# A change to a kernel

A Trainium2 kernel in Tile. Each change is traced through the code before it is run; then its result is given, and at the end why.

## The kernel

This version passes the check below. Parts that the changes do not touch are left out, as marked.

~~~python
import math
from contextlib import ExitStack
import numpy as np
import concourse.bass as bass
import concourse.bacc as bacc
import concourse.tile as tile
from concourse import mybir
from concourse.bass_utils import run_bass_kernel_spmd
from concourse.masks import make_identity
from concourse._compat import with_exitstack
F32 = mybir.dt.float32
I32 = mybir.dt.int32
# ... lines 13 to 18 left out
P = 128
T = 256
H = 16
D = 8
BT = 4
BLK = BT * P
E0, FF = 8, 512
E1 = 15
HID = 384
EPS = 1e-5
NEG = -1e30
ROWS = ("b_v0", "b_c", "gamma", "beta", "b_v3", "b_proj", "b_router", "b_r2")
def head_of(m, j):
    return 8 * (m // 2) + 2 * j + m % 2
PERM = np.array([D * head_of(m, j) + d for m in range(4) for j in range(4) for d in range(D)])
def tables(nb):
    f = np.float32
    p = np.arange(P)
    inner = p % 32
    t = {}
    freqs = (f(1.0) / f(10000.0) ** (np.arange(0, D, 2, dtype=f) / f(D))).astype(f)
    ang = np.arange(T, dtype=f)[:, None] * freqs[None, :]
    pair = (p % D) // 2
    t["cos"] = np.cos(ang).astype(f)[:, pair].T
    t["sin"] = np.sin(ang).astype(f)[:, pair].T * np.where(p % 2 == 0, f(-1), f(1))[:, None]
    ang2 = np.arange(nb, dtype=f)[:, None] * freqs[None, :]
    which, sign = (p % D) % (D // 2), np.where(p % D < D // 2, f(1), f(-1))
    t["turn"] = (np.cos(ang2).astype(f)[:, which] + np.sin(ang2).astype(f)[:, which] * sign).T
    shift = np.stack([-((inner == 2 * m) | (inner == 2 * m + 1)).astype(f) for m in range(4)], 1)
    own = {"shift": np.repeat(shift[:, :, None], P, 2)}
    place = np.stack([((inner == 8 + 2 * m) | (inner == 9 + 2 * m)).astype(f) for m in range(4)], 1)
    keys = np.arange(T, dtype=f)
    own["shift3"] = shift[:, :, None] + place[:, :, None] * keys
    m, j = np.meshgrid(np.arange(4), np.arange(4), indexing="ij")
    slope = (0.5 ** (head_of(m, j) + 1.0) * math.sqrt(D)).astype(f)
    hi = (slope.view(np.uint32) + np.uint32(0x800) & np.uint32(0xFFFFF000)).view(f)
    fixed = np.zeros((4, 32), f)
    fixed[:, 8:16:2] = hi.T
    fixed[:, 9:16:2] = (slope - hi).T
    own["fixed"] = np.broadcast_to(np.tile(fixed.reshape(1, 1, P), (1, 2, 1)), (P, 2, P))
    own["slopes"] = np.broadcast_to(fixed.reshape(P, 1), (P, P))
    t["later"] = np.where(p[None, :] > p[:, None], f(NEG), f(0))
    t["laterT"] = t["later"].T
    t["upper"] = (p[:, None] < p[None, :]).astype(f)
    t["pick8"] = np.broadcast_to(np.arange(E0, 0, -1, dtype=f), (P, E0))
    t["pick15"] = np.broadcast_to(np.arange(E1, 0, -1, dtype=f), (P, E1))
    at, n = {}, 0
    for k, v in t.items():
        at[k] = (n, n + v.shape[1])
        n += v.shape[1]
    return np.ascontiguousarray(np.concatenate(list(t.values()), 1), dtype=f), at, own
@with_exitstack
def four_layers(ctx: ExitStack, tc: tile.TileContext, a: dict, out: bass.AP, at: dict):
    nc = tc.nc
    V, S, G, PE = nc.vector, nc.scalar, nc.gpsimd, nc.tensor
    N = a["x"].shape[0]
    NT = N // P
    NBLK = N // BLK
    CAP = max(math.ceil(N * 2 * 1.25 / E0), 1)
    const = ctx.enter_context(tc.tile_pool(name="const", bufs=1))
    wts = ctx.enter_context(tc.tile_pool(name="wts", bufs=1))
    work = ctx.enter_context(tc.tile_pool(name="work", bufs=2))
    small = ctx.enter_context(tc.tile_pool(name="small", bufs=3))
# ... lines 82 to 90 stand in the diff
            xb[i], a["x"][i * BLK : (i + 1) * BLK, :].rearrange("(t p) d -> p t d", p=P)
        )
    def load(name, shape=None, src=None, dtype=F32, tag=None):
        src = a[name] if src is None else src
        t = wts.tile(list(shape or src.shape), dtype, tag=tag or name, name=name)
        nc.sync.dma_start(t, src)
        return t
    for i in range(NBLK):
        load_x(i)
    tab = load("tables")
    def c(name):
        return tab[:, at[name][0] : at[name][1]]
    cols = load("cols")
    rows_w = a["rows"].shape[1]
    rows = load("rows", (P, rows_w), a["rows"].partition_broadcast(P))
    row = {}
    n = 0
    for name in ROWS:
        w = {"b_router": E1, "b_r2": E0}.get(name, P)
        row[name] = rows[:, n : n + w]
        n += w
    def load_moe(l):
        w1 = load(f"W1_{l}", (P, E0, FF), a[f"W1_{l}"].rearrange("e d f -> d e f"), tag="moe1")
        w2 = load(
            f"W2_{l}", (P, E0, FF // P, P), a[f"W2_{l}"].rearrange("e (c p) d -> p e c d", p=P), tag="moe2"
        )
        return w1, w2
    wr0 = load("Wr_0")
    wa0 = load("attn_0")
    moe = {0: load_moe(0)}
    wbc = load("bc_1")
    wr1 = load("router_1")
    sw = load("shared_1")
    ew1 = load("eW1", (P, E1, P), a["eW1"].rearrange("e d h -> d e h"))
    ew2 = load("eW2", (P, E1, P), a["eW2"].rearrange("e h d -> h e d"))
    eb1 = load("eb1")
    eb2 = load("eb2")
    wa2 = load("attn_2")
    wr2 = load("Wr_2")
    b1_2 = load("b1_2")
    b2_2 = load("b2_2")
    wa3 = load("attn_3")
    wproj = load("proj_3")
    ident = const.tile([P, P], F32, tag="ident", name="ident")
# ... lines 135 to 142 stand in the diff
        G.memset(t, 0.0)
        for k in range(2):
            G.memset(t[:, :, :, 32 * k + D : 32 * k + D + 1], 1.0)
        vaug.append(t)
    maxs = []
    for i in range(2):
        t = const.tile([P, 2, P], F32, tag=f"maxs{i}", name=f"maxs{i}")
        nc.sync.dma_start(t, a["fixed"])
        maxs.append(t)
    def rounded(name):
        raw = work.tile(list(a[name].shape), F32, tag="e", bufs=4, name=f"{name}_raw")
        nc.sync.dma_start(raw, a[name])
        t = const.tile(list(a[name].shape), F32R, tag=name, name=name)
        G.tensor_copy(t, raw)
        return t
    shift, shift3, slopes = rounded("shift"), rounded("shift3"), rounded("slopes")
    half = {}
# ... lines 160 to 165 stand in the diff
        for i, src in enumerate(srcs):
            st = small.tile([P, BT, 6], F32, tag="bnst", name=f"bnst_{name}_{i}")
# ... lines 168 to 177 stand in the diff
                k = i * BT + t
                V.tensor_scalar(
# ... lines 180 to 195 stand in the diff
            return small.tile([P, n, ne], F32, tag=tag, bufs=2 if tag == "cur" else 1, name=f"{tag}_{nm}")
        def thin(tag):
            return small.tile([P, n], F32, tag=tag, bufs=2, name=f"{tag}_{nm}")
        def over(x):
            return x.unsqueeze(2).to_broadcast([P, n, ne])
        def along(x):
            return x.unsqueeze(1).to_broadcast([P, n, ne])
        lg = wide("lg")
        if bias is None:
            V.tensor_copy(lg, logits)
        else:
            V.tensor_tensor(lg, logits, along(bias), ALU.add)
        mx = thin("mx")
        V.tensor_reduce(mx, lg, AX.X, ALU.max)
        V.tensor_tensor(lg, lg, over(mx), ALU.subtract)
        S.activation(lg, lg, AF.Exp)
        sm = thin("sm")
        V.tensor_reduce(sm, lg, AX.X, ALU.add)
        rs = thin("rs")
        V.reciprocal(rs, sm)
        pr = wide("pr")
        V.tensor_tensor(pr, lg, over(rs), ALU.mult)
        cur, sel = pr, None
        for i in range(k):
            mx = thin("mx")
            V.tensor_reduce(mx, cur, AX.X, ALU.max)
            key = wide("lg")
            V.tensor_tensor(key, cur, over(mx), ALU.is_equal)
            V.tensor_tensor(key, key, along(pick), ALU.mult)
            mk = thin("mk")
            V.tensor_reduce(mk, key, AX.X, ALU.max)
            hot = wide("hot")
            V.tensor_tensor(hot, key, over(mk), ALU.is_equal)
            if i < k - 1:
                nxt = wide("cur")
                V.scalar_tensor_tensor(nxt, hot, -2.0, cur, ALU.mult, ALU.add)
                cur = nxt
            if sel is None:
                sel = wide("sel")
                V.tensor_copy(sel, hot)
            else:
                V.tensor_tensor(sel, sel, hot, ALU.add)
        V.tensor_tensor(gates, pr, sel, ALU.mult)
    def capacity(g):
        def wide(name):
            return work.tile([P, E0, NT], F32, tag="e", bufs=4, name=name)
        def over(x):
            return x.unsqueeze(2).to_broadcast([P, E0, NT])
# ... lines 244 to 250 stand in the diff
        V.memset(thr, 0)
        cmp = wide("cap_cmp")
        for bit in range(29, -1, -1):
            cand = small.tile([P, E0], I32, tag="cap_cand", name=f"cand{bit}")
            V.tensor_scalar(cand, thr, 1 << bit, None, ALU.bitwise_or)
            V.tensor_tensor(cmp, g, over(cand.bitcast(F32)), ALU.is_ge)
            tot = total(cmp, f"b{bit}")
# ... lines 258 to 263 stand in the diff
        V.tensor_tensor(cmp, g, tf, ALU.is_equal)
# ... lines 265 to 271 stand in the diff
        V.memset(keep[:, :, 0:1], 0.0)
        run = wide("cap_run")
        runf = run.rearrange("p e t -> p (e t)")
        V.tensor_tensor_scan(
# ... lines 276 to 282 stand in the diff
        V.tensor_tensor(run, run, cmp, ALU.mult)
        V.tensor_tensor(run, run, above, ALU.add)
        V.tensor_tensor(g, g, run, ALU.mult)
    def spread(l, i, src, name, inner):
# ... lines 287 to 297 stand in the diff
        return work.tile([P, 2, BLK], F32R, tag=f"half{s}", bufs=1, name=f"half{s}_{l}_{i}")
    def queries_keys(l, i):
# ... lines 300 to 350 stand in the diff
            dst = va[:, :, :, 32 * k : 32 * k + D]
            if l == 2:
                V.tensor_copy(dst, src)
# ... lines 354 to 377 stand in the diff
                    s1 = two_banks(f"s1_{nm}_{m}{u}")
                    for q in range(2):
                        for jj in range(2):
                            st = slice(32 * (2 * u + jj), 32 * (2 * u + jj) + 32)
                            lo = q * P if causal else q * T
                            w = P if causal and q == 0 else T
                            PE.matmul(
                                s1[:, jj, lo : lo + w],
                                qx[st, m, q * P : (q + 1) * P],
                                kx[st, m, : w],
                                start=not causal or q == 0, stop=not causal,
                            )
                    if causal:
                        for jj in range(2):
                            st = slice(32 * (2 * u + jj), 32 * (2 * u + jj) + 32)
                            for lo, w in ((0, P), (P, T)):
                                PE.matmul(
                                    s1[:, jj, lo : lo + w], slopes[st, :], shift3[st, m, 0:w],
                                    start=False, stop=False,
                                )
                        for jj in range(2):
                            hide_later(s1[:, jj, :], "later")
                        for q, (lo, hi) in enumerate(((0, P), (P, P + T))):
                            V.tensor_reduce(mraw[:, m, 2 * u : 2 * u + 2, q], s1[:, :, lo:hi], AX.X, ALU.max)
                    else:
                        V.tensor_reduce(
# ... lines 404 to 424 stand in the diff
                        lo, hi = k * T, w if k else T
                        for jj in range(2):
                            st = slice(32 * (2 * u + jj), 32 * (2 * u + jj) + 32)
                            PE.matmul(
                                s2[:, jj, lo:hi], kx[st, m, k * P : (k + 1) * P],
                                qx[st, m, T - (hi - lo) : T],
                                start=k == 0, stop=False,
                            )
                    for jj in range(2):
                        st = slice(32 * (2 * u + jj), 32 * (2 * u + jj) + 32)
                        if causal:
                            for k in range(2):
                                lo, hi = k * T, w if k else T
                                PE.matmul(
                                    s2[:, jj, lo:hi], shift3[st, m, k * P : (k + 1) * P],
                                    top[st, T - (hi - lo) :], start=False, stop=False,
                                )
                            hide_later(s2[:, jj, :], "laterT")
                        else:
                            PE.matmul(
                                s2[:, jj, :].rearrange("p (k q) -> p k q", k=2), shift[st, m, :],
                                top[st, :].unsqueeze(1).to_broadcast([32, 2, T]), start=False, stop=True,
# ... lines 447 to 466 stand in the diff
                        tr[:, (2 * q + half) * P : (2 * q + half + 1) * P],
                        avs[:, half * T + q * P : half * T + (q + 1) * P], ident,
                    )
            t4 = tr.rearrange("p (g s r) -> p g s r", s=2, r=16)
            rc = small.tile([P, 16, 2, 1], F32, tag="rc", name=f"rc_{nm}")
            V.reciprocal(rc, t4[:, :, :, D : D + 1])
            y = work.tile([P, 2, P], F32, tag="y", name=f"y_{nm}")
            V.tensor_tensor(
                y.rearrange("p q (g s d) -> p (q g) s d", s=2, d=D), t4[:, :, :, 0:D],
                rc.to_broadcast([P, 16, 2, D]), ALU.mult,
            )
            xs = xb[i][:, 2 * bb : 2 * bb + 2, :]
# ... lines 479 to 497 stand in the diff
                xb[i][:, t, :], po[:, t * P : (t + 1) * P], gate(t), xb[i][:, t, :], ALU.mult, ALU.add
            )
    def experts(l, i, w1, w2, bias, gate):
# ... lines 501 to 526 stand in the diff
            PE.transpose(tr[:ne, t * P : (t + 1) * P], g[:, t, :], ident)
        gT = work.tile([ne, BLK], F32, tag="gT", bufs=1, name=f"gT{l}_{i}")
        V.tensor_copy(gT, tr[:ne, :])
        return gT
    def add_rows(i, po):
# ... lines 532 to 551 stand in the diff
    V.reciprocal(lam[:, 0:1], lam[:, 0:1])
    V.tensor_scalar(lam[:, 1:2], lam[:, 0:1], -1.0, 1.0, ALU.mult, ALU.add)
    V.tensor_tensor(lam[:, 2:3], lam[:, 1:2], cols[:, 7:8], ALU.mult)
    decay = const.tile([P, BLK], F32, tag="decay", name="decay")
# ... lines 556 to 668 stand in the diff
def layout(i):
    cat, asc = np.concatenate, np.ascontiguousarray
    nb = i["L0_attn_x"].shape[0]
    swap = np.arange(P) ^ 1
    w, b = i["L0_attn_W_qkv"], i["L0_attn_b_qkv"]
    q, k, v = w[:P][PERM], w[P : 2 * P][PERM], w[2 * P :]
    bq, bk, bv = b[:P][PERM], b[P : 2 * P][PERM], b[2 * P :]
    w3, b3 = i["L3_attn_W_attn"], i["L3_attn_b_attn"]
    a = {
# ... lines 678 to 680 left out
        "cols": np.stack(
# ... lines 682 to 684 left out
        "rows": cat(
# ... lines 686 to 695 left out
        "eW1": i["L1_ffn_eW1"],
        "eW2": i["L1_ffn_eW2"],
# ... lines 698 to 702 left out
        "b1_2": i["L2_ffn_b1"].reshape(E0 * FF // P, P).T,
        "W2_2": i["L2_ffn_W2"],
        "b2_2": i["L2_ffn_b2"],
        "attn_3": cat([w3[:, :P][:, PERM], w3[:, P : 2 * P][:, PERM], w3[:, 2 * P :]], 1),
        "proj_3": i["L3_attn_W_proj"],
        "ffn_3": cat(
            [i["L3_ffn_w_gate"].T, i["L3_ffn_w_up"].T,
             i["L3_ffn_w_down"].T.reshape(HID // P, P, P).transpose(1, 0, 2).reshape(P, HID)], 1,
# ... lines 711 to 713 left out
def kernel(**inputs):
    inputs = {n: np.asarray(x) for n, x in inputs.items()}
# ... lines 716 to 718 left out
    for name, x in layout(inputs).items():
        arrays[f"in_{name}"] = x
        args[name] = nc.dram_tensor(f"in_{name}", x.shape, mybir.dt.from_np(x.dtype), kind="ExternalInput").ap()
# ... lines 722 to 726 left out
~~~

## The check

Each version is built for the chip and then run in the instruction-level simulator with its race detector on. The run must end, and the outputs must be finite and agree with the reference within bounds. A version can fail by a data race, a semaphore race, a deadlock, NaN or inf, wrong values, a read of memory that it has not written, or a refusal by the build. The simulator fills memory that was never written with NaN and refuses most reads of bytes that still belong to an earlier tile. Tile gives a tile its slot at its first write; tiles of one tag take their slots in the order in which the code first writes them, while other ready work may be reordered; a deadlock over slots is found when the kernel is built. The race detector takes semaphore waits and drains, with what follows from them, as order. Queue order serves between TensorE's matmuls and transposes, except in the row-tile case below; on another engine it does not order a compute instruction's write after an earlier compute instruction's read, whatever the distance. It also counts as data races, when nothing orders them, two engines on one PSUM bank and 32-partition quadrant, reads included; two matmuls from different row tiles of one tiling mode into one bank and quadrant; and two Pool instructions in which different Q7 cores both read or both write the same 16 partitions, the cores being counted from each operand's start partition. A wait on an engine's compute instruction covers its earlier compute instructions. Most reads of SBUF or PSUM bytes last written under another tensor's name are refused, padding included.

## Change 1, to the kernel above

~~~diff
--- before.py
+++ after.py
@@ -82,9 +82,13 @@
     ps = ctx.enter_context(tc.tile_pool(name="ps", bufs=1, space=PSUM))
     dram = ctx.enter_context(tc.tile_pool(name="dram", bufs=2, space=bass.MemoryType.DRAM))
     def two_banks(name):
-        return ps.tile([P, 2, BLK], F32, tag="s", bufs=3, name=name)
-    def one_bank(name):
-        return ps.tile([P, BLK], F32, tag="o", bufs=2, name=name)
+        return ps.tile([P, 2, BLK], F32, tag="s", bufs=2, name=name)
+    def one_bank(name, tag="ph", bufs=2):
+        return ps.tile([P, BLK], F32, tag=tag, bufs=bufs, name=name)
+    def av_bank(name):
+        return one_bank(name, "av", 1)
+    def po_bank(name):
+        return one_bank(name, "po", 1)
     xb = [const.tile([P, BT, P], F32, tag=f"x{i}", name=f"x{i}") for i in range(NBLK)]
     def load_x(i):
         nc.sync.dma_start(
@@ -135,8 +139,6 @@
     make_identity(nc, ident)
     ones = const.tile([P, P], F32, tag="ones", name="ones")
     V.memset(ones, 1.0)
-    eps = const.tile([P, 1], F32, tag="eps", name="eps")
-    V.memset(eps, EPS)
     vaug = []
     for i in range(2):
         t = const.tile([P, BT, H // 2, 48], F32, tag=f"vaug{i}", name=f"vaug{i}")
@@ -160,6 +162,19 @@
     for name, src in (("ident", ident), ("later", c("later")), ("laterT", c("laterT"))):
         half[name] = const.tile([P, P], BF16, tag=f"{name}16", name=f"{name}16")
         G.tensor_copy(half[name], src)
+    def inverse_root(var, n, name):
+        def thin(tag, dtype=F32):
+            return small.tile([P, n], dtype, tag=tag, bufs=2, name=f"{tag}_{name}")
+        ve, half, y, t = thin("nv"), thin("nh", I32), thin("ny"), thin("nt")
+        V.tensor_scalar(ve, var, EPS, None, ALU.add)
+        V.tensor_scalar(half, ve.bitcast(I32), 1, None, ALU.logical_shift_right)
+        V.tensor_scalar(y.bitcast(I32), half, -1.0, float(0x5F3759DF), ALU.mult, ALU.add)
+        for _ in range(3):
+            V.tensor_tensor(t, y, y, ALU.mult)
+            V.tensor_tensor(t, t, ve, ALU.mult)
+            V.tensor_scalar(t, t, -0.5, 1.5, ALU.mult, ALU.add)
+            V.tensor_tensor(y, y, t, ALU.mult)
+        return y
     def normalize(srcs, dst_of, name):
         n = len(srcs) * BT
         mv = small.tile([P, n, 2], F32, tag="mv", name=f"mv_{name}")
@@ -168,10 +183,7 @@
             for t in range(BT):
                 V.bn_stats(st[:, t, :], src[:, t, :])
                 V.bn_aggr(mv[:, i * BT + t, :], st[:, t, :])
-        sd = small.tile([P, n], F32, tag="sd", name=f"sd_{name}")
-        S.activation(sd, mv[:, :, 1], AF.Sqrt, bias=eps)
-        rs = small.tile([P, n], F32, tag="rstd", name=f"rstd_{name}")
-        V.reciprocal(rs, sd)
+        rs = inverse_root(mv[:, :, 1], n, name)
         for i, src in enumerate(srcs):
             dst = dst_of(i)
             for t in range(BT):
@@ -180,16 +192,15 @@
                     dst[:, t, :], src[:, t, :], mv[:, k, 0:1], rs[:, k : k + 1], ALU.subtract, ALU.mult
                 )
     xn, xT = {}, {}
-    def pre_norm(l, blks):
-        for i in blks:
-            xn[i] = work.tile([P, BT, P], F32, tag="xn", bufs=4, name=f"xn{l}_{i}")
-        normalize([xb[i] for i in blks], lambda k: xn[blks[k]], f"{l}_{blks[0]}")
-        for i in blks:
-            tr = one_bank(f"trx{l}_{i}")
-            for t in range(BT):
-                PE.transpose(tr[:, t * P : (t + 1) * P], xn[i][:, t, :], ident)
-            xT[i] = work.tile([P, BLK], F32, tag="xT", bufs=8, name=f"xT{l}_{i}")
-            S.copy(xT[i], tr)
+    def pre_norm(l, i):
+        xn[i] = work.tile([P, BT, P], F32, tag="xn", bufs=2, name=f"xn{l}_{i}")
+        normalize([xb[i]], lambda k: xn[i], f"{l}_{i}")
+        tr = one_bank(f"trx{l}_{i}")
+        for t in range(BT):
+            PE.transpose(tr[:, t * P : (t + 1) * P], xn[i][:, t, :], ident)
+        tag, bufs = ("xT", NBLK) if l % 2 == 0 else ("xTo", 2)
+        xT[l, i] = work.tile([P, BLK], F32, tag=tag, bufs=bufs, name=f"xT{l}_{i}")
+        S.copy(xT[l, i], tr)
     def route(l, n, ne, k, logits, bias, pick, gates):
         nm = f"{l}_{n}_{nc.next_id()}"
         def wide(tag):
@@ -244,7 +255,7 @@
         def total(x, name):
             part = small.tile([P, E0], F32, tag="cap_part", name=f"part_{name}")
             V.tensor_reduce(part, x, AX.X, ALU.add)
-            tot = one_bank(f"tot_{name}")
+            tot = po_bank(f"tot_{name}")
             PE.matmul(tot[:, :E0], ones, part, start=True, stop=True)
             return tot[:, :E0]
         thr = const.tile([P, E0], I32, tag="cap_thr", name="cap_thr")
@@ -258,6 +269,7 @@
             hit = small.tile([P, E0], I32, tag="cap_hit", name=f"hit{bit}")
             V.tensor_scalar(hit, tot, float(CAP), None, ALU.is_ge)
             V.scalar_tensor_tensor(thr, hit, bit, thr, ALU.logical_shift_left, ALU.bitwise_or)
+            yield 1
         tf = over(thr.bitcast(F32))
         above = wide("cap_above")
         V.tensor_tensor(above, g, tf, ALU.is_gt)
@@ -265,7 +277,7 @@
         room = const.tile([P, E0], F32, tag="cap_room", name="cap_room")
         V.tensor_scalar(room, total(above, "above"), -1.0, float(CAP), ALU.mult, ALU.add)
         flat = cmp.rearrange("p e t -> p (e t)")
-        sums = one_bank("cap_sums")
+        sums = po_bank("cap_sums")
         PE.matmul(sums[:, : E0 * NT], ones, flat, start=True, stop=True)
         keep = wide("cap_keep")
         V.memset(keep, 1.0)
@@ -276,7 +288,7 @@
             runf, keep.rearrange("p e t -> p (e t)"), sums[:, : E0 * NT], 0.0, ALU.mult, ALU.add
         )
         V.tensor_tensor(runf, runf, sums[:, : E0 * NT], ALU.subtract)
-        own = one_bank("cap_own")
+        own = po_bank("cap_own")
         PE.matmul(own[:, : E0 * NT], c("upper"), flat, start=True, stop=True)
         V.tensor_tensor(runf, runf, own[:, : E0 * NT], ALU.add)
         V.tensor_tensor(run, run, over(room), ALU.is_lt)
@@ -287,11 +299,13 @@
         mem = dram.tile([P, 2, 2, BLK], F32, tag=name, name=f"{name}m_{l}_{i}")
         for rep in range(2):
             nc.sync.dma_start(mem[:, rep, :, :] if inner else mem[:, :, rep, :], src.bitcast(F32))
-        rows = mem.rearrange("(m d) a b t -> (d a b) m t", m=4)
+        return mem.rearrange("(m d) a b t -> (d a b) m t", m=4)
+    def fetch(l, b):
         got = []
-        for b in range(BLK // T):
-            dst = work.tile([P, 4, T], F32R, tag=f"{name}x", bufs=2, name=f"{name}x_{l}_{i}_{b}")
-            nc.sync.dma_start(dst.bitcast(F32), rows[:, :, b * T : (b + 1) * T])
+        for name, rows in zip("qk", qk[l, b // 2]):
+            dst = work.tile([P, 4, T], F32R, tag=f"{name}x", bufs=2, name=f"{name}x_{l}_{b}")
+            at_ = b % 2 * T
+            nc.sync.dma_start(dst.bitcast(F32), rows[:, :, at_ : at_ + T])
             got.append(dst)
         return got
     def halves(l, i, s):
@@ -300,51 +314,54 @@
         got = []
         for s in range(2):
             x = halves(l, i, s)
-            pq = two_banks(f"pq{s}_{l}_{i}")
             if l == 0:
                 parts = []
                 for k, ang in enumerate(("cos", "sin")):
+                    pq = one_bank(f"pq{s}{k}_{l}_{i}")
                     PE.matmul(
-                        pq[:, k, :], wa0[:, (2 * s + k) * P : (2 * s + k + 1) * P], xT[i], start=True, stop=True
+                        pq, wa0[:, (2 * s + k) * P : (2 * s + k + 1) * P], xT[l, i], start=True, stop=True
                     )
                     u = work.tile([P, BLK], F32, tag="blk", bufs=4, name=f"rope{s}{k}_{i}")
                     V.scalar_tensor_tensor(
                         u.rearrange("p (b t) -> p b t", t=T),
-                        pq[:, k, :].rearrange("p (b t) -> p b t", t=T),
+                        pq.rearrange("p (b t) -> p b t", t=T),
                         cols[:, 2 * s + k : 2 * s + k + 1],
                         c(ang).unsqueeze(1).to_broadcast([P, BLK // T, T]),
                         ALU.add,
                         ALU.mult,
                     )
                     parts.append(u)
+                    yield 2
                 f = work.tile([P, BLK], F32, tag="blk", bufs=4, name=f"rope2{s}_{i}")
                 G.tensor_tensor(f, parts[0], parts[1], ALU.add)
                 S.copy(x[:, 0, :], f)
                 G.tensor_tensor(x[:, 1, :], f, x[:, 0, :].bitcast(F32), ALU.subtract)
             else:
                 w = wa2 if l == 2 else wa3
-                PE.matmul(pq[:, 0, :], w[:, s * P : (s + 1) * P], xT[i], start=True, stop=True)
+                pq = one_bank(f"pq{s}_{l}_{i}")
+                PE.matmul(pq, w[:, s * P : (s + 1) * P], xT[l, i], start=True, stop=True)
                 for b in range(BLK // T):
                     k = slice(b * T, (b + 1) * T)
                     if l == 2:
                         turn = c("turn")[:, i * (BLK // T) + b : i * (BLK // T) + b + 1]
-                        S.activation(x[:, 0, k], pq[:, 0, k], AF.Copy, scale=turn)
+                        S.activation(x[:, 0, k], pq[:, k], AF.Copy, scale=turn)
                         V.scalar_tensor_tensor(
-                            x[:, 1, k], pq[:, 0, k], turn, x[:, 0, k].bitcast(F32), ALU.mult, ALU.subtract
+                            x[:, 1, k], pq[:, k], turn, x[:, 0, k].bitcast(F32), ALU.mult, ALU.subtract
                         )
                 if l == 3:
                     bias = cols[:, 4 + s : 5 + s]
-                    S.activation(x[:, 0, :], pq[:, 0, :], AF.Identity, bias=bias)
+                    S.activation(x[:, 0, :], pq, AF.Identity, bias=bias)
                     V.scalar_tensor_tensor(
-                        x[:, 1, :], pq[:, 0, :], bias, x[:, 0, :].bitcast(F32), ALU.add, ALU.subtract
+                        x[:, 1, :], pq, bias, x[:, 0, :].bitcast(F32), ALU.add, ALU.subtract
                     )
             got.append(spread(l, i, x, "qk"[s], s == 1))
-        return got
+            yield 2
+        qk[l, i] = got
     def values(l, i):
         w = {0: wa0[:, 4 * P : 5 * P], 2: wa2[:, 2 * P : 3 * P], 3: wa3[:, 2 * P : 3 * P]}[l]
         pv = one_bank(f"pv{l}_{i}")
         for t in range(BT):
-            PE.matmul(pv[:, t * P : (t + 1) * P], xT[i][:, t * P : (t + 1) * P], w, start=True, stop=True)
+            PE.matmul(pv[:, t * P : (t + 1) * P], xT[l, i][:, t * P : (t + 1) * P], w, start=True, stop=True)
         va = vaug[i % 2]
         for k in range(2):
             src = pv.rearrange("p (t h k d) -> p t h k d", t=BT, k=2, d=D)[:, :, :, k, :]
@@ -354,24 +371,31 @@
             else:
                 b = row[f"b_v{l}"].rearrange("p (h k d) -> p h k d", k=2, d=D)[:, :, k, :]
                 V.tensor_tensor(dst, src, b.unsqueeze(1).to_broadcast([P, BT, H // 2, D]), ALU.add)
-        return va
+        vals[l, i] = va
+        yield 2
     scale = 1.0 / math.sqrt(D)
     def hide_later(s, which):
         PE.matmul(
             s.rearrange("p (g k) -> p g k", g=2)[:, :, 0:P],
             half["ident"], half[which].unsqueeze(1).to_broadcast([P, 2, P]), start=False, stop=True,
         )
-    def attention(l, i):
-        qxs, kxs = queries_keys(l, i)
-        va = values(l, i)
-        causal = l == 3
-        if causal:
+    qk, vals = {}, {}
+    def prepare(l, i):
+        yield from values(l, i)
+        yield from queries_keys(l, i)
+        if l == 3:
             G.tensor_tensor(
                 xb[i], xb[i], row["b_proj"].unsqueeze(1).to_broadcast([P, BT, P]), ALU.add
             )
+    def attention(l, i, between=None):
+        va = vals[l, i]
+        fetched = [fetch(l, i * (BLK // T) + b) for b in range(BLK // T)]
+        causal = l == 3
         for bb in range(BLK // T):
             nm = f"{l}_{i}_{bb}"
-            qx, kx = qxs[bb], kxs[bb]
+            if bb and between is not None:
+                yield from between
+            qx, kx = fetched[bb]
             mraw = small.tile([P, 4, 4, 2], F32, tag="mraw", bufs=2, name=f"mraw_{nm}")
             for m in range(4):
                 for u in range(2):
@@ -404,21 +428,35 @@
                             mraw[:, m, 2 * u : 2 * u + 2, :], s1.rearrange("p j (q k) -> p j q k", q=2),
                             AX.X, ALU.max,
                         )
+                    yield 1
             mx = maxs[bb]
             parts = mx.rearrange("p q (j r) -> p q j r", r=32)
             raw = mraw.rearrange("p m j q -> p q j m")
             for q in range(2):
                 G.tensor_copy(parts[:, q, :, 0:8:2].bitcast(F32R), raw[:, q])
                 G.tensor_tensor(parts[:, q, :, 1:8:2], raw[:, q], parts[:, q, :, 0:8:2], ALU.subtract)
-            tr = one_bank(f"trm_{nm}")
+            tr = av_bank(f"trm_{nm}")
             for q in range(2):
                 PE.transpose(tr[:, q * P : (q + 1) * P], mx[:, q, :], ident)
             top = work.tile([P, T], F32R, tag="top", name=f"top_{nm}")
             S.copy(top, tr[:, :T])
-            av = one_bank(f"av_{nm}")
+            yield 2
+            av = av_bank(f"av_{nm}")
             w = P + T if causal else 2 * T
+            es = {}
+            def products(m):
+                half, slot = divmod(m, 2)
+                for k in range(2):
+                    w0 = P if causal and k else 0
+                    for j in range(4):
+                        PE.matmul(
+                            av[32 * j : 32 * j + 32, half * T + w0 : (half + 1) * T],
+                            va[:, 2 * bb + k, 4 * half + j, 16 * slot : 16 * slot + 32],
+                            es[m][j // 2][:, j % 2, k * T : k * T + T - w0],
+                            start=k == 0 and slot == 0, stop=k == 1 and slot == 1,
+                        )
             for m in range(4):
-                pr = []
+                es[m] = []
                 for u in range(2):
                     s2 = two_banks(f"s2_{nm}_{m}{u}")
                     for k in range(2):
@@ -447,20 +485,16 @@
                             )
                     e = work.tile([P, 2, 2 * T], F32, tag="e", bufs=4, name=f"e_{nm}_{m}{u}")
                     S.activation(e[:, :, :w], s2[:, :, :w], AF.Exp, scale=scale)
-                    pr.append(e)
-                half, slot = divmod(m, 2)
-                for k in range(2):
-                    w0 = P if causal and k else 0
-                    for j in range(4):
-                        PE.matmul(
-                            av[32 * j : 32 * j + 32, half * T + w0 : (half + 1) * T],
-                            va[:, 2 * bb + k, 4 * half + j, 16 * slot : 16 * slot + 32],
-                            pr[j // 2][:, j % 2, k * T : k * T + T - w0],
-                            start=k == 0 and slot == 0, stop=k == 1 and slot == 1,
-                        )
-            avs = work.tile([P, 2 * T], F32, tag="avs", name=f"avs_{nm}")
+                    es[m].append(e)
+                    yield 1
+                if m:
+                    products(m - 1)
+                    yield 1
+            products(3)
+            yield 1
+            avs = work.tile([P, 2 * T], F32, tag="avs", bufs=1, name=f"avs_{nm}")
             S.copy(avs, av)
-            tr = one_bank(f"tra_{nm}")
+            tr = av_bank(f"tra_{nm}")
             for half in range(2):
                 for q in range(2):
                     PE.transpose(
@@ -479,19 +513,20 @@
             if not causal:
                 G.tensor_tensor(xs, xs, y, ALU.add)
             else:
-                tr = one_bank(f"try_{nm}")
+                tr = av_bank(f"try_{nm}")
                 for q in range(2):
                     PE.transpose(tr[:, q * P : (q + 1) * P], y[:, q, :], ident)
-                yT = work.tile([P, T], F32, tag="yT", name=f"yT_{nm}")
+                yT = work.tile([P, T], F32, tag="yT", bufs=1, name=f"yT_{nm}")
                 S.copy(yT, tr[:, :T])
-                po = one_bank(f"poy_{nm}")
+                po = av_bank(f"poy_{nm}")
                 for q in range(2):
                     PE.matmul(po[:, q * P : (q + 1) * P], yT[:, q * P : (q + 1) * P], wproj, start=True, stop=True)
                 V.tensor_tensor(xs, xs, po[:, :T].rearrange("p (q d) -> p q d", q=2), ALU.add)
-    def logits_of(i, w, ne, po, at_tile):
+            yield 2
+    def logits_of(l, i, w, ne, po, at_tile):
         for t in range(BT):
             k = at_tile + t
-            PE.matmul(po[:, k * ne : (k + 1) * ne], xT[i][:, t * P : (t + 1) * P], w, start=True, stop=True)
+            PE.matmul(po[:, k * ne : (k + 1) * ne], xT[l, i][:, t * P : (t + 1) * P], w, start=True, stop=True)
     def add_gated(i, po, gate):
         for t in range(BT):
             V.scalar_tensor_tensor(
@@ -501,26 +536,27 @@
         nf = FF // P
         for e in range(E0):
             hs = []
-            for f in range(0, nf, 2):
-                hT = work.tile([P, 2, BLK], F32, tag="hT", bufs=2, name=f"hT{l}_{i}_{e}{f}")
-                ph = two_banks(f"ph{l}_{i}_{e}{f}")
-                for k in range(2):
-                    PE.matmul(ph[:, k, :], w1[:, e, (f + k) * P : (f + k + 1) * P], xT[i], start=True, stop=True)
-                    if bias is not None:
-                        S.activation(
-                            hT[:, k, :], ph[:, k, :], AF.Relu, bias=bias[:, e * nf + f + k : e * nf + f + k + 1]
-                        )
-                    hs.append(hT[:, k, :])
+            for f in range(nf):
+                hT = work.tile([P, BLK], F32, tag="hT", bufs=5, name=f"hT{l}_{i}_{e}{f}")
+                ph = one_bank(f"ph{l}_{i}_{e}{f}")
+                PE.matmul(ph, w1[:, e, f * P : (f + 1) * P], xT[l, i], start=True, stop=True)
                 if bias is None:
                     S.activation(hT, ph, AF.Relu)
-            po = one_bank(f"po{l}_{i}_{e}")
+                else:
+                    S.activation(hT, ph, AF.Relu, bias=bias[:, e * nf + f : e * nf + f + 1])
+                hs.append(hT)
+                yield 1
+            po = po_bank(f"po{l}_{i}_{e}")
             for t in range(BT):
                 for f in range(nf):
                     PE.matmul(
                         po[:, t * P : (t + 1) * P], hs[f][:, t * P : (t + 1) * P], w2[:, e, f, :],
                         start=f == 0, stop=f == nf - 1,
                     )
+                if t < BT - 1:
+                    yield 1
             add_gated(i, po, lambda t: gate(e, t))
+            yield 1
     def gates_T(l, i, g, ne):
         tr = one_bank(f"trg{l}_{i}")
         for t in range(BT):
@@ -532,20 +568,17 @@
         xf = xb[i].rearrange("p t d -> p (t d)")
         V.tensor_tensor(xf, xf, po, ALU.add)
     g0 = const.tile([P, E0, NT], F32, tag="g0", name="g0")
-    lg0 = one_bank("lg0")
-    for i in range(0, NBLK, 2):
-        blks = list(range(i, min(i + 2, NBLK)))
-        pre_norm(0, blks)
-        for k in blks:
-            logits_of(k, wr0, E0, lg0, k * BT)
-    route(
-        0, NT, E0, 2, lg0[:, : NT * E0].rearrange("p (t e) -> p t e", e=E0), None, c("pick8"),
-        g0.rearrange("p e t -> p t e"),
-    )
-    capacity(g0)
-    for i in range(NBLK):
-        attention(0, i)
-        experts(0, i, *moe[0], None, lambda e, t, i=i: g0[:, e, i * BT + t : i * BT + t + 1])
+    def route_0():
+        lg = po_bank("lg0")
+        for i in range(NBLK):
+            pre_norm(0, i)
+            logits_of(0, i, wr0, E0, lg, i * BT)
+        route(
+            0, NT, E0, 2, lg[:, : NT * E0].rearrange("p (t e) -> p t e", e=E0), None, c("pick8"),
+            g0.rearrange("p e t -> p t e"),
+        )
+    def ffn_0(i):
+        yield from experts(0, i, *moe[0], None, lambda e, t: g0[:, e, i * BT + t : i * BT + t + 1])
     lam = const.tile([P, 3], F32, tag="lam", name="lam")
     S.activation(lam[:, 0:1], cols[:, 6:7], AF.Exp, scale=-1.0)
     V.tensor_scalar(lam[:, 0:1], lam[:, 0:1], 1.0, None, ALU.add)
@@ -556,113 +589,172 @@
     V.memset(decay, 1.0)
     V.tensor_scalar(decay, decay, lam[:, 0:1], None, ALU.mult)
     V.memset(decay.rearrange("p (b t) -> p b t", t=T)[:, :, 0:1], 0.0)
-    def recurrence(blks):
-        zs = {}
-        for i in blks:
-            pb = one_bank(f"pb_{i}")
-            PE.matmul(pb, wbc[:, 0:P], xT[i], start=True, stop=True)
-            v = work.tile([P, BLK], F32, tag="blk", bufs=4, name=f"v1_{i}")
-            S.activation(v, pb, AF.Identity, bias=lam[:, 2:3], scale=lam[:, 1:2])
-            h = work.tile([P, BLK], F32, tag="blk", bufs=4, name=f"h1_{i}")
-            V.tensor_tensor_scan(h, decay, v, 0.0, ALU.mult, ALU.add)
-            po = one_bank(f"po1_{i}")
-            for t in range(BT):
-                PE.matmul(
-                    po[:, t * P : (t + 1) * P], h[:, t * P : (t + 1) * P], wbc[:, P : 2 * P],
-                    start=True, stop=True,
-                )
-            z = zs[i] = work.tile([P, BT, P], F32, tag="blk", bufs=4, name=f"z_{i}")
-            V.tensor_tensor(z, xn[i], po.rearrange("p (t d) -> p t d", t=BT), ALU.add)
-            G.tensor_tensor(z, z, row["b_c"].unsqueeze(1).to_broadcast([P, BT, P]), ALU.add)
-        normalize([zs[i] for i in blks], lambda k: zs[blks[k]], f"z_{blks[0]}")
-        for i in blks:
-            z = zs[i]
-            G.tensor_tensor(z, z, row["gamma"].unsqueeze(1).to_broadcast([P, BT, P]), ALU.mult)
-            G.tensor_tensor(z, z, row["beta"].unsqueeze(1).to_broadcast([P, BT, P]), ALU.add)
-            G.tensor_tensor(xb[i], xb[i], z, ALU.add)
-    def experts_1(i):
+    cw, g2 = {}, {}
+    def recurrence(i):
+        pre_norm(1, i)
         lg = one_bank(f"lg1_{i}")
-        logits_of(i, wr1, E1, lg, 0)
-        cw = small.tile([P, BT, E1 + 1], F32, tag="cw", name=f"cw_{i}")
-        V.memset(cw[:, :, E1 : E1 + 1], 1.0)
+        logits_of(1, i, wr1, E1, lg, 0)
+        cw[i] = small.tile([P, BT, E1 + 1], F32, tag="cw", name=f"cw_{i}")
+        V.memset(cw[i][:, :, E1 : E1 + 1], 1.0)
         route(
             1, BT, E1, 3, lg[:, : BT * E1].rearrange("p (t e) -> p t e", e=E1), row["b_router"],
-            c("pick15"), cw[:, :, 0:E1],
+            c("pick15"), cw[i][:, :, 0:E1],
         )
-        cT = gates_T(1, i, cw, E1 + 1)
-        for e in range(-1, E1):
+        yield 3
+        pb = one_bank(f"pb_{i}")
+        PE.matmul(pb, wbc[:, 0:P], xT[1, i], start=True, stop=True)
+        v = work.tile([P, BLK], F32, tag="blk", bufs=4, name=f"v1_{i}")
+        S.activation(v, pb, AF.Identity, bias=lam[:, 2:3], scale=lam[:, 1:2])
+        h = work.tile([P, BLK], F32, tag="blk", bufs=4, name=f"h1_{i}")
+        V.tensor_tensor_scan(h, decay, v, 0.0, ALU.mult, ALU.add)
+        yield 2
+        po = one_bank(f"po1_{i}")
+        for t in range(BT):
+            PE.matmul(
+                po[:, t * P : (t + 1) * P], h[:, t * P : (t + 1) * P], wbc[:, P : 2 * P],
+                start=True, stop=True,
+            )
+        z = work.tile([P, BT, P], F32, tag="blk", bufs=4, name=f"z_{i}")
+        V.tensor_tensor(z, xn[i], po.rearrange("p (t d) -> p t d", t=BT), ALU.add)
+        G.tensor_tensor(z, z, row["b_c"].unsqueeze(1).to_broadcast([P, BT, P]), ALU.add)
+        yield 2
+        normalize([z], lambda k: z, f"z_{i}")
+        G.tensor_tensor(z, z, row["gamma"].unsqueeze(1).to_broadcast([P, BT, P]), ALU.mult)
+        G.tensor_tensor(z, z, row["beta"].unsqueeze(1).to_broadcast([P, BT, P]), ALU.add)
+        G.tensor_tensor(xb[i], xb[i], z, ALU.add)
+        yield 1
+    def ffn_1(i):
+        cT = gates_T(1, i, cw[i], E1 + 1)
+        hidden = {}
+        def up(e):
             w1 = sw[:, 0:P] if e < 0 else ew1[:, e, :]
-            w2 = sw[:, P : 2 * P] if e < 0 else ew2[:, e, :]
             b1 = cols[:, 8:9] if e < 0 else eb1[:, e : e + 1]
             ph = one_bank(f"ph1_{i}_{e}")
-            PE.matmul(ph, w1, xT[i], start=True, stop=True)
-            hT = work.tile([P, BLK], F32, tag="hT", bufs=2, name=f"h1T_{i}_{e}")
-            S.activation(hT, ph, AF.Relu, bias=b1)
-            po = one_bank(f"po1_{i}_{e}")
+            PE.matmul(ph, w1, xT[1, i], start=True, stop=True)
+            hidden[e] = work.tile([P, BLK], F32, tag="hT", bufs=5, name=f"h1T_{i}_{e}")
+            S.activation(hidden[e], ph, AF.Relu, bias=b1)
+        up(-1)
+        yield 1
+        for e in range(-1, E1):
+            if e + 1 < E1:
+                up(e + 1)
+                yield 1
+            w2 = sw[:, P : 2 * P] if e < 0 else ew2[:, e, :]
+            po = po_bank(f"po1_{i}_{e}")
             for t in range(BT):
                 s = slice(t * P, (t + 1) * P)
-                PE.matmul(po[:, s], hT[:, s], w2, start=True, stop=e >= 0)
+                PE.matmul(po[:, s], hidden[e][:, s], w2, start=True, stop=e >= 0)
                 if e < 0:
                     PE.matmul(po[:, s], cT[:, s], eb2, start=False, stop=True)
             if e < 0:
                 add_rows(i, po)
             else:
-                add_gated(i, po, lambda t: cw[:, t, e : e + 1])
-    for i in range(0, NBLK, 2):
-        blks = list(range(i, min(i + 2, NBLK)))
-        pre_norm(1, blks)
-        recurrence(blks)
-        for k in blks:
-            experts_1(k)
-    moe[2] = load_moe(2)
-    for i in range(0, NBLK, 2):
-        blks = list(range(i, min(i + 2, NBLK)))
-        pre_norm(2, blks)
-        for k in blks:
-            attention(2, k)
-            lg = one_bank(f"lg2_{k}")
-            logits_of(k, wr2, E0, lg, 0)
-            g = small.tile([P, BT, E0], F32, tag="g2", name=f"g2_{k}")
-            route(
-                2, BT, E0, 1, lg[:, : BT * E0].rearrange("p (t e) -> p t e", e=E0), row["b_r2"],
-                c("pick8"), g,
-            )
-            gT = gates_T(2, k, g, E0)
-            po = one_bank(f"pb2_{k}")
-            for t in range(BT):
-                s = slice(t * P, (t + 1) * P)
-                PE.matmul(po[:, s], gT[:, s], b2_2, start=True, stop=True)
-            add_rows(k, po)
-            experts(2, k, *moe[2], b1_2, lambda e, t, g=g: g[:, t, e : e + 1])
-    w3i = load("ffn_3", dtype=I32, tag="eW1")
-    w3 = wts.tile([P, 3, HID], F32, tag="eW2", name="w3")
-    V.tensor_scalar(w3, w3i.rearrange("p (s h) -> p s h", s=3), float(np.float32(1.0 / 127.0)), None, ALU.mult)
+                add_gated(i, po, lambda t: cw[i][:, t, e : e + 1])
+            yield 1
+    def prepare_2(k):
+        pre_norm(2, k)
+        yield 2
+        yield from prepare(2, k)
+        lg = one_bank(f"lg2_{k}")
+        logits_of(2, k, wr2, E0, lg, 0)
+        g = g2[k] = small.tile([P, BT, E0], F32, tag="g2", bufs=NBLK, name=f"g2_{k}")
+        route(
+            2, BT, E0, 1, lg[:, : BT * E0].rearrange("p (t e) -> p t e", e=E0), row["b_r2"],
+            c("pick8"), g,
+        )
+        yield 2
+        gT = gates_T(2, k, g, E0)
+        po = one_bank(f"pb2_{k}")
+        for t in range(BT):
+            s = slice(t * P, (t + 1) * P)
+            PE.matmul(po[:, s], gT[:, s], b2_2, start=True, stop=True)
+        add_rows(k, po)
+        yield 2
+    def ffn_2(k):
+        yield from experts(2, k, *moe[2], b1_2, lambda e, t: g2[k][:, t, e : e + 1])
+    w3 = {}
+    def weights_3():
+        w3i = load("ffn_3", dtype=I32, tag="eW1")
+        w3[0] = wts.tile([P, 3, HID], F32, tag="eW2", name="w3")
+        V.tensor_scalar(
+            w3[0], w3i.rearrange("p (s h) -> p s h", s=3), float(np.float32(1.0 / 127.0)), None, ALU.mult
+        )
     nh = HID // P
-    def gated(i):
-        hs = []
+    def prepare_3(k):
+        pre_norm(3, k)
+        yield 2
+        yield from prepare(3, k)
+    def ffn_3(i):
+        hs = wts.tile([P, nh, BLK], F32, tag="eW1", name=f"h3_{i}")
         for f in range(nh):
             s = slice(f * P, (f + 1) * P)
-            pp = two_banks(f"pp_{i}_{f}")
-            for k in range(2):
-                PE.matmul(pp[:, k, :], w3[:, k, s], xT[i], start=True, stop=True)
-            g = work.tile([P, BLK], F32, tag="blk", bufs=4, name=f"g3_{i}_{f}")
-            S.activation(g, pp[:, 0, :], AF.Silu)
-            if f % 2 == 0:
-                h = work.tile([P, 2, BLK], F32, tag="hT", bufs=2, name=f"h3_{i}_{f}")
-            V.tensor_tensor(h[:, f % 2, :], pp[:, 1, :], g, ALU.mult)
-            hs.append(h[:, f % 2, :])
-        po = one_bank(f"po3_{i}")
+            pg, pu = one_bank(f"pg_{i}_{f}"), one_bank(f"pu_{i}_{f}")
+            PE.matmul(pg, w3[0][:, 0, s], xT[3, i], start=True, stop=True)
+            PE.matmul(pu, w3[0][:, 1, s], xT[3, i], start=True, stop=True)
+            t = work.tile([P, BLK], F32, tag="blk", bufs=4, name=f"t3_{i}_{f}")
+            S.activation(t, pg, AF.Tanh, scale=0.5)
+            V.scalar_tensor_tensor(t, t, 1.0, pg, ALU.add, ALU.mult)
+            V.tensor_tensor(hs[:, f, :], pu, t, ALU.mult)
+            yield 2
+        po = po_bank(f"po3_{i}")
         for t in range(BT):
             s = slice(t * P, (t + 1) * P)
             for f in range(nh):
-                PE.matmul(po[:, s], hs[f][:, s], w3[:, 2, f * P : (f + 1) * P], start=f == 0, stop=f == nh - 1)
-        add_rows(i, po)
-    for i in range(0, NBLK, 2):
-        blks = list(range(i, min(i + 2, NBLK)))
-        pre_norm(3, blks)
-        for k in blks:
-            attention(3, k)
-            gated(k)
+                PE.matmul(po[:, s], hs[:, f, s], w3[0][:, 2, f * P : (f + 1) * P], start=f == 0, stop=f == nh - 1)
+        xf = xb[i].rearrange("p t d -> p (t d)")
+        V.scalar_tensor_tensor(xf, po, 0.5, xf, ALU.mult, ALU.add)
+        yield 2
+    def side_by_side(*streams):
+        live = [[0.0, total, g] for g, total in streams]
+        while live:
+            x = min(live, key=lambda x: x[0] / x[1])
+            try:
+                x[0] += next(x[2])
+            except StopIteration:
+                live.remove(x)
+    def chain(*gens):
+        for g in gens:
+            yield from g
+    ATT, PREP, FFN0, FFN1, REC, FFN3 = 50, 14, 64, 32, 8, 8
+    route_0()
+    for _ in prepare(0, 0):
+        pass
+    for slot in range(NBLK + NBLK + NBLK + 3):
+        streams = []
+        if slot == 0:
+            streams.append((capacity(g0), 30))
+        if slot < NBLK:
+            nxt = prepare(0, slot + 1) if slot + 1 < NBLK else None
+            streams.append((attention(0, slot, nxt), ATT + PREP))
+        f = slot - 1
+        if 0 <= f < NBLK:
+            streams.append((ffn_0(f), FFN0))
+        elif NBLK <= f < 2 * NBLK:
+            streams.append((ffn_1(f - NBLK), FFN1))
+        elif 2 * NBLK <= f < 3 * NBLK:
+            streams.append((ffn_2(f - 2 * NBLK), FFN0))
+        if slot == NBLK + 1:
+            moe[2] = load_moe(2)
+        if slot == 2 * NBLK + 1:
+            weights_3()
+        k = slot - NBLK
+        if 0 <= k < NBLK:
+            streams.append((recurrence(k), REC))
+        k = slot - NBLK - 2
+        if 0 <= k < NBLK:
+            streams.append((prepare_2(k), PREP + 6))
+        k = slot - NBLK - 3
+        if 0 <= k < NBLK:
+            streams.append((attention(2, k), ATT))
+        k = slot - 2 * NBLK - 2
+        if 0 <= k < NBLK:
+            streams.append((prepare_3(k), PREP + 2))
+        k = slot - 2 * NBLK - 3
+        if 0 <= k < NBLK:
+            streams.append((attention(3, k), ATT))
+            streams.append((ffn_3(k), FFN3))
+        side_by_side(*streams)
+        if 0 <= k < NBLK:
             nc.sync.dma_start(
                 out[k * BLK : (k + 1) * BLK, :].rearrange("(t p) d -> p t d", p=P), xb[k]
             )
~~~

### Trace

1. Inventory, in diff order.
- PSUM tags: `s` goes from 3 to 2 slots of two banks; `o` becomes `ph` (2), `av` (1) and `po` (1).
- `eps` and the `Sqrt` are replaced by `inverse_root`, tags `nv`, `nh`, `ny`, `nt`.
- `pre_norm` takes one block; `xn` has 2 buffers, `xT` has NBLK, and a new `xTo` has 2.
- `capacity` becomes a generator on `po`.
- `spread` only writes DRAM; `fetch` reads it later. `queries_keys`, `values` and `prepare` are generators filling `qk` and `vals`.
- `attention` yields, keeps `es`, and issues `products` one `m` late; `avs` and `yT` drop to 1 buffer.
- `experts`: `hT` is one block with 5 buffers. Layers 1 to 3 are split into `recurrence`, `ffn_1`, `prepare_2`, `ffn_2`, `prepare_3` and `ffn_3`.
- `Silu` becomes `Tanh`; `h3` lives in tag `eW1`.
- A slot loop interleaves all streams.

2. PSUM space. 2×2 + 2 + 1 + 1 = 8 banks, and the Trainium skill's PSUM page gives 8 banks of 2 KiB per partition. Each one-bank tile is 512 fp32 = 2 KiB. It fits exactly.

3. SBUF. The old code keeps every layer-0 `xT` alive from the routing to `experts` with 8 buffers, so NBLK is at most 8. At 8: `xT` is unchanged, `xTo` +4 KiB, `hT` 8 to 10 KiB, `xn` −4, `avs` −2, `yT` −1. No net growth beyond small tiles (`g2` is 128 B each).

4. `inverse_root`. `ve = var + EPS`; bits shifted right by 1 into I32; then `half * -1.0 + 0x5F3759DF`. Is integer arithmetic inexact? The Vector page says operands compute in fp32, exact only below 2^24. Near 1.6e9 the spacing is 128, about 1e-5 relative in the seed's mantissa. The seed error of about 3.4% falls to roughly 1.8e-3, 5e-6, then fp32 rounding after three steps. `y` is first written through its own bitcast and then read as F32, the same tile. Neither instruction mixes a bit operation with arithmetic. It closes.

5. Slot order of data. `attention(0,k)` is in slot k, `ffn_0(k)` in k+1, `recurrence(k)` in NBLK+k, `ffn_1(k)` in NBLK+k+1, `prepare_2(k)` in NBLK+k+2, `attention(2,k)` in NBLK+k+3, `ffn_2(k)` in 2NBLK+k+1, `prepare_3(k)` in 2NBLK+k+2, `attention(3,k)` and `ffn_3(k)` in 2NBLK+k+3. With NBLK = 4, k = 0: 0, 1, 4, 5, 6, 7, 9, 10, 11. For k = 3: 3, 4, 7, 8, 9, 10, 12, 13, 14; the last loop slot is 3·4+2 = 14. Each `pre_norm` follows every earlier update of `xb[k]`, provided NBLK ≥ 2. Slots are drained before the next starts, so each read follows its write in code order.

6. `vaug[i % 2]`. In slot s, attention reads parity k while preparation writes parity k+1. At the turn from layer 2 to 3, slot 2NBLK+2 has `attention(2, NBLK-1)` and `prepare_3(0)`. For even NBLK they are buffers 1 and 0. For odd NBLK they would collide in code order. The printed lines do not show an odd count. `maxs` has one attention per slot.

7. `xTo`, `xn`. Slot NBLK+k holds `xT[1,k-1]` (read by `ffn_1`) and the new `xT[1,k]`: two. Layer 3 starts at 2NBLK+2, after `ffn_1` ends at 2NBLK. `xn1_k` lives across recurrence's yields beside one `xn2`: two. `xT[2,k]` takes a slot freed by `ffn_0`. No shortage.

8. Tag `e`, 4 slots, is used by both `capacity` and `attention(0,0)` in slot 0. `cap_cmp` is written first and held, leaving 3. At m = 1, es[0] has two and es[1][0] one; es[1][1] waits. Products(0), emitted next, needs only es[0], `va` and `av`, so it can run and free two. Could the tail (`above`, `keep`, `run`, all live with `cmp`) fall between es[m][0] and es[m][1]? That would be a slot cycle. Attention's yields per half: 8 + 2 + (2+3+3+3) + 1 + 2 = 24; two halves 48, plus preparation 2+12 = 14, giving 62 of its weight 64. Capacity's tail needs 31 calls; at 30/30 its ratio is 1.0, while attention never exceeds 62/64 = 0.969 and is therefore exhausted first. The tail comes after every `e` of slot 0, so the cycle does not form.

9. Tag `po`, one slot. `ffn_2` and `ffn_3` share slots when NBLK ≥ 3, and `experts` yields with `po` half written. Can `po3` be emitted there? `ffn_3` reaches its `po` at 6/8 = 0.75. `ffn_2` is earlier in the list and wins the tie at 48/64, moving to 49; expert 5 ended at 48 (8 yields each). At 49 only one `hT` of expert 6 is issued, so `po` is closed. In slot 0 only capacity uses `po`, and each total is read before its yield; `sums` is last read before `own` is written.

10. Tags `ph` and `av`. Every `ph` tile is written and read between two yields: `trx`, `pq`, `pv`, `lg`, `trg`, `pb`, `po1`, `ph`. `pg` and `pu` take both slots and are read at once. In `av`, `trm` is copied to `top` before `av`; `av` goes to `avs` before `tra`; `try` and `poy` follow likewise. Start flags: `start` at m = 2 clears the bank's bits after half 0 has stopped, harmless since half 0 receives no more adds.

11. `hT`: four held per expert, fifth for the next one; `ffn_1` holds two. `blk`: rope needs three, recurrence and `ffn_3` few. DRAM `q`/`k`: one being written and one fetched. `qx`/`kx`: both halves fetched at attention's start, their slots waiting only on the previous attention.

12. Weights. `load_moe(2)` is issued at slot NBLK+1, after `ffn_0` ended at NBLK. `weights_3` at 2NBLK+1 reuses `eW1`/`eW2` after `ffn_1` ended at 2NBLK. `h3` reuses `eW1` after `w3i` was converted, size 3·512 against 15·128 floats: fits.

13. Layer 3 math: t = tanh(g/2), (t+1)·g·u, then 0.5·po added: 0.5g(1+tanh(g/2)) is silu. Each Vector instruction has one PSUM tensor input, which the PSUM page requires.

14. Forecast. The riskiest new access is the shared `e` tag in slot 0, closed by `streams.append((capacity(g0), 30))` against 62 of 64. Remaining doubt: the unseen block count's parity and the builder's handling of blocked slots. A pass is expected.

Verdict before the run: it passes the check (chance of passing: 82 in 100).

### Result

The version passed the check. It also gave the right result on a Trainium2 chip.

## Why change 1 passed

A near version deadlocked:

~~~text
DeadlockException: Deadlock detected!
Tile hT2_2_23_13539 (needed by I-13542, InstActivation from kernel.py::534) is waiting for a slot of tag 'hT' of pool 'work' (bufs=5); all of that tag's slots are held by h3_0_0_13270, h3_0_1_13508, hT2_2_20_13489, hT2_2_21_13523, hT2_2_22_13535.
Tile pq1_3_1_13616 (needed by I-13617, InstMatmult from kernel.py::330) is waiting for a slot of tag 'ph' of pool 'ps' (bufs=2); all of that tag's slots are held by ph2_2_23_13540, ph2_2_30_13612.
If the tiles on a line above must be live at the same time, raise bufs= for their tag or give some of them another tag.
  line 805, in kernel: with tile.TileContext(nc) as tc:
~~~

From that version to this one (the hunks that bear on the fault; 2 others are left out):

~~~diff
--- before.py
+++ after.py
@@ -674,5 +686,5 @@
         yield from prepare(3, k)
     def ffn_3(i):
-        hs = []
+        hs = wts.tile([P, nh, BLK], F32, tag="eW1", name=f"h3_{i}")
         for f in range(nh):
             s = slice(f * P, (f + 1) * P)
@@ -683,7 +695,5 @@
             S.activation(t, pg, AF.Tanh, scale=0.5)
             V.scalar_tensor_tensor(t, t, 1.0, pg, ALU.add, ALU.mult)
-            h = work.tile([P, BLK], F32, tag="hT", bufs=5, name=f"h3_{i}_{f}")
-            V.tensor_tensor(h, pu, t, ALU.mult)
-            hs.append(h)
+            V.tensor_tensor(hs[:, f, :], pu, t, ALU.mult)
             yield 2
         po = po_bank(f"po3_{i}")
@@ -691,5 +701,5 @@
             s = slice(t * P, (t + 1) * P)
             for f in range(nh):
-                PE.matmul(po[:, s], hs[f][:, s], w3[0][:, 2, f * P : (f + 1) * P], start=f == 0, stop=f == nh - 1)
+                PE.matmul(po[:, s], hs[:, f, s], w3[0][:, 2, f * P : (f + 1) * P], start=f == 0, stop=f == nh - 1)
         xf = xb[i].rearrange("p t d -> p (t d)")
         V.scalar_tensor_tensor(xf, po, 0.5, xf, ALU.mult, ALU.add)
~~~

The place most easily broken is tag `hT`, five slots, in the slots where `ffn_2` and `ffn_3` run side by side. `experts` needs four `hT` tiles live until its `po` matmuls. In the near version `ffn_3` also took its three `h3` tiles from `hT`, held across `yield 2` until the `po3` matmuls: 4 + 3 = 7 live against 5.

The message shows exactly that. `hT2_2_23` (expert 2, f 3) waits while `h3_0_0`, `h3_0_1` and `hT2_2_20` to `22` hold all five. The three `hT2_2` tiles cannot be finished with before `hT2_2_23` exists. The two `h3` tiles wait for a third, whose turn in the tag comes later. The full `ph` line follows: `ph2_2_23` cannot be read, `ph2_2_30` stands behind it, and `pq1_3_1` gets no slot.

Here `hs = wts.tile([P, nh, BLK], F32, tag="eW1", name=f"h3_{i}")` takes the three blocks out of `hT`. Experts then have four plus one spare. `eW1` is free by then: `ffn_1` has ended and `w3i` has been converted. The deciding rule, slots per tag handed out in code order, comes from the check and the message. Two other hunks are left out; the message names only the tags `hT` and `ph`.

The trace in hindsight. Steps 11 and 12 decide it: "four held per expert, fifth for the next one" and `h3` in `eW1`, 1536 floats within 1920. They close the real risk, though neither asks what would happen if `h3` shared `hT`; step 14 calls the `e` tag riskiest instead, whereas the run shown puts the near fault in `hT`. Recounts agree: 62 of 64 in step 8, the tie at 48/64 in step 9, 8 banks in step 2. Step 6 rested on the left-out block count; `hT2_2_23` shows at least three blocks, and the pass settles the parity doubt for this input only. The printed lines do not give the block count; if step 6 is right that an odd count collides, the count here is even.

To carry over. When generator streams are interleaved, add up, for each shared tag, the tiles every stream holds at once before its consuming instruction is emitted, and compare the sum with `bufs`; where it is larger, check that an instruction that does not need the waiting tile can run and free a slot, as products(0) does in step 8.
